# A change to a kernel

A Trainium2 kernel in raw Bass for eight cores. Each change is traced through the code before it is run; then its result is given, and at the end why.

## The inputs

From the reference program:

~~~python
kernel_name = 'mk_early_fusion_embed_d1_tok_img768_r4_5ec75c'
~~~

The reference program's inputs, by name, type and shape, before any split over the cores:

~~~text
x: float32 [32, 3, 96, 96]
x_txt: int32 [32, 128]
mask_BS_i1_0: int32 [32, 128]
L0_tok_gamma: float32 [3840]
L0_tok_beta: float32 [3840]
L0_tok_W: float32 [3840, 192]
L0_tok_b: float32 [192]
L0_txt_emb_word: float32 [8000, 192]
L0_txt_emb_pos: float32 [1024, 192]
L0_txt_emb_ln_s: float32 [192]
L0_txt_emb_ln_b: float32 [192]
L0_txt_Wq: float32 [4, 192, 192]
L0_txt_bq: float32 [4, 192]
L0_txt_Wk: float32 [4, 192, 192]
L0_txt_bk: float32 [4, 192]
L0_txt_Wv: float32 [4, 192, 192]
L0_txt_bv: float32 [4, 192]
L0_txt_Wo: float32 [4, 192, 192]
L0_txt_bo: float32 [4, 192]
L0_txt_ln1_s: float32 [4, 192]
L0_txt_ln1_b: float32 [4, 192]
L0_txt_W1: float32 [4, 192, 768]
L0_txt_b1: float32 [4, 768]
L0_txt_W2: float32 [4, 768, 192]
L0_txt_b2: float32 [4, 192]
L0_txt_ln2_s: float32 [4, 192]
L0_txt_ln2_b: float32 [4, 192]
L0_attn_Wi: float32 [192, 384]
L0_attn_bi: float32 [384]
L0_attn_Wconv: float32 [192, 4]
L0_attn_bconv: float32 [192]
L0_attn_Wdt: float32 [192, 192]
L0_attn_bdt: float32 [192]
L0_attn_WB: float32 [192, 3072]
L0_attn_bB: float32 [3072]
L0_attn_WC: float32 [192, 3072]
L0_attn_bC: float32 [3072]
L0_attn_A_log: float32 [192, 16]
L0_attn_D: float32 [192]
L0_attn_Wo: float32 [192, 192]
L0_attn_bo: float32 [192]
L0_ffn_slot_params: float32 [192, 8, 4]
L0_ffn_scale: float32 []
L0_ffn_W_down: float32 [8, 192, 24]
L0_ffn_b_down: float32 [8, 24]
L0_ffn_W_up: float32 [8, 24, 192]
L0_ffn_b_up: float32 [8, 192]
~~~

## The kernel

This version passes the check below. Parts that the changes do not touch are left out, as marked.

~~~python
from contextlib import ExitStack
import math
import numpy as np
import concourse.bass as bass
from concourse import mybir
ALU = mybir.AluOpType
ACT = mybir.ActivationFunctionType
AX = mybir.AxisListType
F32 = mybir.dt.float32
BF16 = mybir.dt.bfloat16
F16 = mybir.dt.float16
I32 = mybir.dt.int32
P = 128
D = 192
# ... lines 15 to 18 left out
S = 128
# ... lines 20 to 46 left out
class TextWeights:
# ... lines 48 to 99 left out
    def attn_high(self, act, l):
        act.wait_ge(self.attn_loaded, 16 * (self.N_FIRST_ATTN + self.N_ATTN * l))
        w, scalar = self.qkv[:, l % 2], self.nc.scalar
        scalar.mul(w[:, 0], self.qkv_raw[:, 0], W_SCALE)
        scalar.mul(w[:, 2], self.qkv_raw[:, 1], W_SCALE)
        scalar.mul(self.qkv_high3[:], self.qkv_raw[:, 2], self.low_scale[:, 0:1]).then_inc(self.attn_high_done, 1)
# ... lines 106 to 113 left out
    def first_attn_high(self, act):
        act.wait_ge(self.attn_loaded, 16 * self.N_FIRST_ATTN)
        w, scalar = self.qkv[:, 0], self.nc.scalar
        scalar.mul(w[:, 0], self.qkv_raw[:, 0], W_SCALE).then_inc(self.attn_scaled, 1)
        scalar.mul(self.qkv_high3[:], self.qkv_raw[:, 2], self.low_scale[:, 0:1]).then_inc(self.attn_scaled, 1)
        scalar.mul(w[0:D1, 2], self.qkv_raw[0:D1, 2], W_SCALE)
        scalar.mul(w[D1:P, 2], self.qkv_raw[0:D1, 2], W_SCALE).then_inc(self.attn_high_done, 1)
# ... lines 121 to 127 left out
    def ffn_high(self, act, l, part):
        w, scalar = self.w1[:, l % 2], self.nc.scalar
        if part == 0:
            act.wait_ge(self.ffn_loaded, 16 * self.N_FFN * (l + 1))
            scalar.mul(w[:, 0], self.w1_raw[:, 0], W_SCALE)
            scalar.mul(w[:, 2], self.w1_raw[:, 1], W_SCALE)
        else:
            scalar.mul(self.w1_high3[:], self.w1_raw[:, 2], self.low_scale[:, 0:1])
            scalar.mul(self.w2[:, l % 2, 0], self.w2_raw[:], W_SCALE).then_inc(self.ffn_high_done, 1)
# ... lines 137 to 146 left out
class SsmWeights:
# ... lines 148 to 159 left out
    def piece(self, i):
        name, w = (("wB", self.wB), ("wC", self.wC))[i // (self.N_PIECES // 2)]
        c = i % (self.N_PIECES // 2) * self.COLUMNS
        return name, w, slice(c, c + self.COLUMNS)
# ... lines 164 to 173 left out
    def make_high(self, act, i, parts=(0, 1, 2)):
        _, w, at = self.piece(i)
        st, scalar = self.stage[:, i % self.N_BUF], self.nc.scalar
        if 0 in parts:
            self.wait_loaded(act, i)
            scalar.mul(w[:, 0, at], st[:, 0], W_SCALE)
        if 1 in parts:
            scalar.mul(w[:, 2, at], st[:, 1], W_SCALE)
        if 2 in parts:
            scalar.mul(self.high[:, i % self.N_BUF], st[:, 2], self.low_scale[:, 0:1]).then_inc(self.high_done, 1)
# ... lines 184 to 191 left out
def text_encoder(nc, io, sem, H, consts, weights, ssm_weights, small, front, key_bias, f_h, image_placed, place_image):
    ident, ident_bf, half, q_scale = (consts[k] for k in ("ident", "ident_bf", "half", "q_scale"))
    with ExitStack() as ctx:
        def sb(name, shape, dt=F32):
            return ctx.enter_context(nc.sbuf_tensor(name, shape, dt))
# ... lines 197 to 216 left out
        shift = sb("shift", [P, 4, 3, S], BF16)
# ... lines 218 to 222 left out
        s_const = sem("txt_constants_set")
# ... lines 224 to 242 left out
        def ffn1_banks(w):
            first, second = ((5, 0), (1, 2), (3, 4), (1, 2))[w % B]
            return bank[first][:, 0:512], bank[second][:, 0:256]
# ... lines 246 to 249 left out
        with nc.Block() as block:
            @block.sync
            def _(sp):
# ... lines 253 to 265 left out
                sp.wait_ge(s_const, 3)
# ... lines 267 to 281 left out
            def _(pe):
# ... lines 283 to 333 left out
                def scores(g):
# ... lines 335 to 340 left out
                    for r in range(4):
                        if g and r % 2 == 0:
                            pe.wait_ge(s_exp, 2 * (g - 1) + r // 2 + 1)
                        nc.tensor.matmul(bank[r][:, 0:3 * S].rearrange("p (i s) -> p i s", i=3), ident_bf[:],
                                         key_bias[:, u:u + 1, :].to_broadcast([P, 3, S]), start=True, stop=True)
                    for r0 in (0, 2):
                        for i in range(3):
                            for r in (r0, r0 + 1):
                                at = slice(32 * ROW_GROUP[r], 32 * ROW_GROUP[r] + 32)
                                last = nc.tensor.matmul(bank[r][:, i * S:(i + 1) * S], q16[at, g % 2, i, :], k16[at, g % 2, 0, i, :],
                                                        start=False, stop=True, skip_group_check=True)
                        last.then_inc(s_sc, 1)
                def scores_by_key(g, r0):
                    pe.wait_ge(s_ke, g + 1)
                    pe.wait_ge(s_qv, g + 1)
                    for r in (r0, r0 + 1):
                        pe.wait_ge(s_shift, 4 * g + r + 1)
                        for i in range(3):
                            nc.tensor.matmul(bank[r][:, i * S:(i + 1) * S], shift[:, r, i, :], ident_bf[:], start=(i == 0), stop=True,
                                             skip_group_check=True)
                    for i in range(3):
                        for part in range(2):
                            for r in (r0, r0 + 1):
                                at = slice(32 * ROW_GROUP[r], 32 * ROW_GROUP[r] + 32)
                                last = nc.tensor.matmul(bank[r][:, i * S:(i + 1) * S], k16[at, g % 2, part, i, :], q_valid[at, g % 2, i, :],
                                                        start=False, stop=(part == 1), skip_group_check=True)
                    last.then_inc(s_scT, 1)
                def outputs(g):
# ... lines 369 to 375 left out
                    nc.tensor.matmul(bank[6][:, 2 * S:4 * S].rearrange("p (t s) -> p t s", t=2), ones_row[:],
                                     pad_row[:, u:u + 1].to_broadcast([1, 2, S]), start=True, stop=True)
                    for den, tile in ((0, 0), (1, 0), (None, 1)):
                        for odd in range(2):
                            for c in range(4):
# ... lines 381 to 385 left out
                                at = slice(DH * odd, DH * odd + 2 * DH)
                                out = bank[6][32 * c:32 * (c + 1), (2 * sums + tile) * S:(2 * sums + tile + 1) * S]
                                last = nc.tensor.matmul(out, ones_v[:, at] if sums else v_sb[:, g % 2, pair, at], probsT[:, r, i, :],
                                                        start=False, stop=(odd == 1), skip_group_check=True)
# ... lines 390 to 438 left out
                def keep_busy(l, n, copied=B):
                    pe.wait_ge(s_ke, B * l + copied)
                    for _ in range(n):
                        nc.tensor.matmul(bank[5][:], weights.qkv[:, l % 2, 0, 0:P], weights.qkv[:, l % 2, 0, 0:512], start=True, stop=True)
                def rows_without_keys():
                    for u in range(B):
                        pe.wait_ge(s_nk, 2)
                        last = nc.tensor.matmul(bank[0][:, u * S:(u + 1) * S], no_key[:, u:u + 1].to_broadcast([P, P]), ident_bf[:],
# ... lines 447 to 456 left out
                for l in range(L):
# ... lines 458 to 462 left out
                    if l == 0:
                        keep_busy(l, 8, 2)
                    scores_by_key(g, 0)
                    scores_by_key(g, 2)
                    for u in range(B - 1):
# ... lines 468 to 471 left out
                        else:
                            ffn_x_transposed(g)
                            keep_busy(l, 4)
# ... lines 475 to 503 left out
                    else:
                        keep_busy(l, 4)
                        ffn2(g + 3)
                        keep_busy(l, 11)
                        pe.wait_ge(f_g, 2 * (g + 2) + 2)
                        front.to_channels(pe, 0, bank[3], bank[4])
                        keep_busy(l, 4)
            @block.scalar
            def _(act):
# ... lines 513 to 519 left out
                def x_high(n):
# ... lines 521 to 524 left out
                    nc.scalar.copy(xT16[0:D1, n % 2, 2:4, :],
                                   bank[7][0:D1, S:2 * S].unsqueeze(1).to_broadcast([D1, 2, S])).then_inc(s_xh, 1)
                def copy_v(g, b, pairs):
                    n = pairs.stop - pairs.start
                    return nc.scalar.mul(v_sb[:, g % 2, pairs, :].rearrange("p n (b e) -> p n b e", e=DH)[:, :, 0:3:2, :],
                                         b[:, 3 * S:3 * S + 2 * DH * n].rearrange("p (n b e) -> p n b e", b=2, e=DH), 1.0 / W_SCALE)
                def high_kv(g):
# ... lines 532 to 535 left out
                    nc.scalar.mul(k16[:, g % 2, 0].rearrange("p t s -> p (t s)"), bank[5][:, 0:3 * S], 1.0 / W_SCALE)
                    copy_v(g, bank[5], slice(0, 4)).then_inc(s_kh, 1)
                def high_qv(g):
# ... lines 539 to 541 left out
                    nc.scalar.mul(q_masked[:].rearrange("p t s -> p (t s)"), bank[4][:, 0:3 * S], q_scale[:, 0:1])
                    copy_v(g, bank[4], slice(4, 6)).then_inc(s_qh, 1)
# ... lines 544 to 567 left out
                act.wait_ge(s_const, 1)
                x_high(0)
                act.wait_ge(s_const, 2)
# ... lines 571 to 632 left out
            def _(dve):
# ... lines 634 to 642 left out
                def halves_q(g):
# ... lines 644 to 650 left out
                    nc.vector.tensor_tensor(q_valid[:, g % 2], q16[:, g % 2], valid[:, g % B:g % B + 1, :].to_broadcast([P, 3, S]),
# ... lines 652 to 829 left out
            def _(pool):
# ... lines 831 to 847 left out
                    l, u = divmod(w, B)
                    if u == 0:
                        weights.wait_ffn_rows(pool, l)
                    pool.wait_ge(s_h, w + 1)
                    nc.gpsimd.tensor_tensor(h_b2[:, u, :], H[:, u, :], weights.b2_rows[:, l % 2], ALU.add).then_inc(s_hb, 1)
                def shifts(g, r0):
                    pool.wait_ge(s_max, 2 * g + r0 // 2 + 1)
                    if g:
                        pool.wait_ge(s_scT, 2 * (g - 1) + r0 // 2 + 1)
                    for r in (r0, r0 + 1):
                        nc.gpsimd.tensor_tensor(shift[:, r], key_bias[:, g % B:g % B + 1, :].to_broadcast([P, 3, S]),
                                                neg_max[:, r].unsqueeze(2).to_broadcast([P, 3, S]), ALU.add).then_inc(s_shift, 1)
                nc.gpsimd.memset(xT16[:, :, 3], 1.0).then_inc(s_const, 1)
                nc.gpsimd.memset(v_sb[:], 0.0)
                for at, value in ((slice(0, DH), 1.0), (slice(DH, 2 * DH), 0.0), (slice(2 * DH, 3 * DH), 1.0)):
                    last = nc.gpsimd.memset(ones_v[:, at], value)
                last.then_inc(s_const, 1)
                for l in range(L):
                    g = l * B
                    shifts(g, 0)
                    shifts(g, 2)
                    if l == 0:
                        pool.wait_ge(image_placed, 16 * B)
                        nc.gpsimd.memset(ssm_weights.stage[:, :, 2], 0.0).then_inc(s_const, 1)
                    if l:
                        ffn_rstd(g - 1)
                    if l == 1:
                        small.setup_pool(pool)
                    if l + 1 == L:
                        front.constants(pool)
                    for u in range(B - 1):
                        shifts(g + u + 1, 0)
                        shifts(g + u + 1, 2)
                        if u:
                            attention_rstd(g + u - 1)
                        if u:
                            h_plus_b2(g + u - 1)
                    attention_rstd(g + LAST - 1)
                    h_plus_b2(g + LAST - 1)
                    attention_rstd(g + LAST)
                    h_plus_b2(g + LAST)
                    for u in range(B - 1):
                        ffn_rstd(g + u)
                    if l + 1 == L:
                        ffn_rstd(g + LAST)
def text_layout(x):
    def with_bias(w, b):
        return np.concatenate([w, b[:, None, :]], axis=1)
    wq = with_bias(x["L0_txt_Wq"], x["L0_txt_bq"])
    wk = with_bias(x["L0_txt_Wk"], x["L0_txt_bk"])
    wv = with_bias(x["L0_txt_Wv"], x["L0_txt_bv"])
    wq_tiles = np.zeros((L, D + 1, 3 * P), np.float32)
    wk_tiles = np.zeros((L, D + 1, 3 * P), np.float32)
    for r in range(4):
        for i, h in enumerate(HEADS_OF_GROUP[r]):
            for a in (i * P + 32 * ROW_GROUP[r], i * P + 32 * ROW_GROUP[r] + DH):
                wq_tiles[:, :, a:a + DH] = wq[:, :, DH * h:DH * h + DH]
                wk_tiles[:, :, a:a + DH] = wk[:, :, DH * h:DH * h + DH]
    wo = with_bias(x["L0_txt_Wo"], x["L0_txt_bo"])
    return dict(
        q_scale=np.where(np.arange(P) % 32 < DH, 0.0, Q_SCALE).astype(np.float32)[:, None],
        emb=x["L0_txt_emb_word"], pos=x["L0_txt_emb_pos"][:S],
        emb_ln_s=x["L0_txt_emb_ln_s"], emb_ln_b=x["L0_txt_emb_ln_b"],
        wqkv=np.concatenate([wq_tiles, wk_tiles, wv], axis=2), wo=wo,
        w1=with_bias(x["L0_txt_W1"], x["L0_txt_b1"]), w2=x["L0_txt_W2"], b2=x["L0_txt_b2"],
        ln1_s=x["L0_txt_ln1_s"], ln1_b=x["L0_txt_ln1_b"], ln2_s=x["L0_txt_ln2_s"], ln2_b=x["L0_txt_ln2_b"],
    )
PD = 16 * 16 * 15
WF = 3 * 18 * 18
CH = 108
NCH = WF // CH
N_TILES = 2
TOK_ROWS = B * N_IMG // N_TILES
def patch_embedding(nc, io, sem, H, H_img, consts, weights, small, key_bias, f_h, s_back):
    ident, half, band, q_scale = consts["ident"], consts["half"], consts["band"], consts["q_scale"]
    R = TOK_ROWS
    with ExitStack() as ctx:
        def sb(name, shape, dt=F32):
            return ctx.enter_context(nc.sbuf_tensor(name, shape, dt, side="right"))
        xw = sb("tok_x", [R, N_TILES, WF])
# ... lines 928 to 934 stand in the diff
        ids = sb("ids", [P, B], I32)
        ids_f = sb("ids_f", [P, 3, B])
        rows_of = sb("rows_of", [P, B], I32)
        const_rows = sb("tok_const", [P, D])
        xc = sb("tok_xc", [R, N_TILES, WF])
        xm = sb("tok_xm", [R, N_TILES, WF])
        junk = sb("tok_junk", [R, WF])
        xT = sb("tok_xT", [CH, N_TILES, NCH, R])
        neg_mean = sb("tok_neg_mean", [R, N_TILES])
        var = sb("tok_var", [R, N_TILES])
        var_eps = sb("tok_var_eps", [R, N_TILES])
        rstd = sb("tok_rstd", [R, N_TILES])
# ... lines 947 to 952 stand in the diff
        s_x, s_w = sem("tok_x_loaded"), sem("tok_w_loaded")
        s_gw, s_const = sem("tok_w_steps"), sem("tok_const_ready")
        s_ids, s_rows, s_gath = sem("txt_ids_loaded"), sem("txt_row_steps"), sem("txt_rows_gathered")
        s_cp = sem("tok_const_product")
        s_xc, s_xm, s_var, s_rs = sem("tok_centred"), sem("tok_weighted"), sem("tok_var"), sem("tok_rstd")
        s_vp = sem("tok_var_sum")
        s_T, s_xT, s_mm, s_out = sem("tok_T"), sem("tok_xT"), sem("tok_mm"), sem("tok_out")
        s_junk = sem("tok_junk")
        pos = sb("pos", [P, D])
        emb_stats, emb_mv = sb("emb_stats", [P, B, 6]), sb("emb_mv", [P, B, 2])
        emb_var, emb_rstd = sb("emb_var", [P, B]), sb("emb_rstd", [P, B])
        s_mask, s_dve = sem("rows_loaded"), sem("txt_dve_steps")
        s_band, s_key = sem("band_made"), sem("key_row_made")
        s_spread, s_mult = sem("rows_spread"), sem("tok_mult_copied")
        s_id = sem("identity_loaded")
        s_var_e, s_rstd_e, s_zero = sem("txt_emb_var"), sem("txt_emb_rstd"), sem("txt_raw_zeroed")
        def over(ap):
            return ap.unsqueeze(1).to_broadcast([P, B, D])
        def place_image(sp):
            for t in range(N_TILES):
                sp.wait_ge(s_out, t + 1)
                for i in range(B // N_TILES):
                    sp.dma_start(H_img[:, t * B // N_TILES + i, :], tok_out[i * N_IMG:(i + 1) * N_IMG, t, :]).then_inc(s_back, 16)
        with nc.Block() as block:
            @block.sync
            def _(sp):
                sp.dma_start(ids[:], io["ids"]).then_inc(s_ids, 16)
                sp.dma_start(xw[:], io["tok_x"]).then_inc(s_x, 16)
                sp.dma_start(mult_row[:].rearrange("a h w -> a (h w)"), io["tok_mult"].unsqueeze(0)).then_inc(s_mask, 16)
                sp.dma_start(mask_row[:], io["mask"].unsqueeze(0)).then_inc(s_mask, 16)
                sp.dma_start(emb_rows[:, 0], io["emb_ln_s"].unsqueeze(0)).then_inc(s_mask, 16)
                sp.dma_start(emb_rows[:, 1], io["emb_ln_b"].unsqueeze(0)).then_inc(s_mask, 16)
                sp.dma_start(consts["ident"][:], io["ident"]).then_inc(s_id, 16)
                sp.dma_start(consts["band_f"][:], io["band"]).then_inc(s_id, 16)
                sp.dma_start(g5[:], io["tok_g5"]).then_inc(s_w, 16)
                sp.dma_start(b5[:], io["tok_b5"]).then_inc(s_w, 16)
                sp.dma_start(b_row[:], io["tok_b"]).then_inc(s_w, 16)
                sp.dma_start(pos[:], io["pos"]).then_inc(s_w, 16)
                sp.dma_start(q_scale[:], io["q_scale"]).then_inc(s_w, 16)
                for shift in range(5):
                    sp.dma_start(w5[:, shift], io["tok_w5"][:, shift]).then_inc(s_w5[shift], 16)
                sp.wait_ge(s_zero, 1)
                weights.load_first_attn(sp)
                weights.load_attn_rows(sp, 0)
                weights.load_ffn(sp, 0)
                weights.load_ffn_rows(sp, 0)
                small.load_early(sp)
            @block.vector
            def _(dve):
# ... lines 1002 to 1007 stand in the diff
                nc.vector.memset(weights.low_scale[:D1], W_SCALE)
                nc.vector.memset(weights.low_scale[D1:96], 0.0)
                nc.vector.memset(weights.low_scale[96:], W_SCALE).then_inc(s_zero, 1)
                V = io["emb"].shape[0]
                dve.wait_ge(s_ids, 16)
                nc.vector.tensor_copy(ids_f[:, 0, :], ids[:]).then_inc(s_rows, 1)
                dve.wait_ge(s_rows, 1)
                nc.vector.tensor_scalar(ids_f[:, 1, :], ids_f[:, 0, :], 0.0, float(V), ALU.is_lt, ALU.mult).then_inc(s_rows, 1)
                dve.wait_ge(s_rows, 2)
                nc.vector.tensor_tensor(ids_f[:, 2, :], ids_f[:, 0, :], ids_f[:, 1, :], ALU.add).then_inc(s_rows, 1)
                dve.wait_ge(s_rows, 3)
                nc.vector.tensor_scalar(rows_of[:], ids_f[:, 2, :], 0.0, float(V - 1), ALU.max, ALU.min).then_inc(s_rows, 1)
                dve.wait_ge(s_mask, 64)
                nc.vector.tensor_scalar(key_row[:], mask_row[:], 0.0, MASKED, ALU.is_le, ALU.mult).then_inc(s_key, 1)
                dve.wait_ge(s_x, 16)
                dve.wait_ge(s_mult, 1)
                for k in range(N_TILES):
                    if k:
                        dve.wait_ge(s_junk, k)
                    nc.vector.tensor_tensor_reduce(junk[:], xw[:, k], mult[:], -1.0 / PD, 0.0,
                                                   ALU.mult, ALU.add, neg_mean[:, k:k + 1]).then_inc(s_junk, 1)
                dve.wait_ge(s_junk, N_TILES)
                for k in range(N_TILES):
                    dve.wait_ge(s_xm, k + 1)
                    if k:
                        dve.wait_ge(s_vp, k)
                    nc.vector.tensor_tensor_reduce(junk[:], xc[:, k], xm[:, k], 1.0 / PD, 0.0,
                                                   ALU.mult, ALU.add, var[:, k:k + 1]).then_inc(s_vp, 1)
                    dve.wait_ge(s_vp, k + 1)
                    nc.vector.tensor_scalar(var_eps[:, k:k + 1], var[:, k:k + 1], EPS, None, ALU.add).then_inc(s_var, 1)
                dve.wait_ge(s_gath, 16 * B)
                dve.wait_ge(s_w, 80)
                nc.vector.tensor_tensor(H[:], H[:], over(pos[:]), ALU.add).then_inc(s_dve, 1)
                dve.wait_ge(s_dve, 1)
                for b in range(B):
                    last = nc.vector.bn_stats(emb_stats[:, b, :], H[:, b, :])
                last.then_inc(s_dve, 1)
                dve.wait_ge(s_dve, 2)
                for b in range(B):
                    last = nc.vector.bn_aggr(emb_mv[:, b, :], emb_stats[:, b, :])
                last.then_inc(s_dve, 1)
                dve.wait_ge(s_dve, 3)
                nc.vector.tensor_scalar(emb_var[:], emb_mv[:, :, 1], EPS_TXT, None, ALU.add).then_inc(s_var_e, 1)
                dve.wait_ge(s_spread, 3)
                dve.wait_ge(s_band, 1)
                nc.vector.tensor_tensor(key_bias[:], tb[6][:].rearrange("p (b s) -> p b s", b=B), band[:].unsqueeze(1).to_broadcast([P, B, S]), ALU.min)
                dve.wait_ge(s_rstd_e, 1)
                for b in range(B):
                    last = nc.vector.tensor_scalar(H[:, b, :], H[:, b, :], emb_mv[:, b, 0:1], emb_rstd[:, b:b + 1], ALU.subtract, ALU.mult)
                last.then_inc(s_dve, 1)
                dve.wait_ge(s_dve, 4)
# ... lines 1059 to 1065 stand in the diff
                        last = nc.vector.scalar_tensor_tensor(w_eff[:, c, :], w5[:, s, c, :], g5[:, s, c:c + 1], w_eff[:, c, :], ALU.mult, ALU.add)
                        if s == 4:
# ... lines 1068 to 1078 stand in the diff
                    nc.vector.scalar_tensor_tensor(tok_out[:, k, :], tb[3 + k][0:R, 0:D], rstd[:, k:k + 1], const_rows[0:R],
                                                   ALU.mult, ALU.add).then_inc(s_out, 1)
            @block.scalar
            def _(act):
                load_table(nc, EXP_AND_LN)
                act.wait_ge(s_spread, 1)
                for i in range(2):
                    last = nc.scalar.copy(mult[:, i * WF // 2:(i + 1) * WF // 2], tb[3 + i][0:R, 0:WF // 2])
                last.then_inc(s_mult, 1)
                for k in range(N_TILES):
                    act.wait_ge(s_junk, k + 1)
                    nc.scalar.activation(xc[:, k], xw[:, k], ACT.Identity, bias=neg_mean[:, k:k + 1]).then_inc(s_xc, 1)
                for k in range(N_TILES):
                    for q in range(3):
                        c, n = 4 * q, min(4, NCH - 4 * q)
                        act.wait_ge(s_T, 3 * k + q + 1)
                        nc.scalar.copy(xT[:, k, c:c + n, :],
                                       tb[q][0:CH, 0:n * P].rearrange("p (c n) -> p c n", c=n)[:, :, 0:R]).then_inc(s_xT, 1)
                act.wait_ge(s_id, 32)
                nc.scalar.copy(band[:], consts["band_f"][:]).then_inc(s_band, 1)
                nc.scalar.copy(consts["ident_bf"][:], ident[:])
# ... lines 1100 to 1108 stand in the diff
            def _(pool):
                pool.wait_ge(s_rows, 4)
                for b in range(B):
                    nc.gpsimd.indirect_dma_start(
                        out=H[:, b, :], out_offset=None, in_=io["emb"],
                        in_offset=bass.IndirectOffsetOnAxis(ap=rows_of[:, b:b + 1], axis=0)).then_inc(s_gath, 16)
                for k in range(N_TILES):
                    pool.wait_ge(s_xc, k + 1)
                    nc.gpsimd.tensor_tensor(xm[:, k], xc[:, k], mult[:], ALU.mult).then_inc(s_xm, 1)
                pool.wait_ge(s_var_e, 1)
                pool.wait_ge(s_zero, 1)
                nc.gpsimd.tensor_tensor(emb_rstd[:], emb_var[:], half[:].to_broadcast([P, B]), ALU.pow).then_inc(s_rstd_e, 1)
                for k in range(N_TILES):
                    pool.wait_ge(s_var, k + 1)
                    nc.gpsimd.tensor_tensor(rstd[:, k:k + 1], var_eps[:, k:k + 1], half[0:R], ALU.pow).then_inc(s_rs, 1)
            @block.tensor
            def _(pe):
                def keep_busy(n):
                    for _ in range(n):
                        nc.tensor.matmul(tb[0][:], warm[:, 0:P], warm[:], start=True, stop=True)
                pe.wait_ge(s_mask, 64)
                pe.wait_ge(s_zero, 1)
                for i in range(2):
                    last = nc.tensor.matmul(tb[3 + i][0:R, 0:WF // 2], ones[0:1, 0:R], mult_row[:, i, :], start=True, stop=True)
                last.then_inc(s_spread, 1)
                nc.tensor.matmul(tb[7][:, 0:2 * D], ones[0:1, :], emb_rows[:].rearrange("a h w -> a (h w)"), start=True, stop=True).then_inc(s_spread, 1)
                pe.wait_ge(s_key, 1)
                nc.tensor.matmul(tb[6][:], ones_bf[:], key_row[:], start=True, stop=True).then_inc(s_spread, 1)
                for k in range(N_TILES):
                    pe.wait_ge(s_xc, k + 1)
                    pe.wait_ge(s_id, 32)
                    for c in range(NCH):
                        if c % 4 == 0 and k:
                            pe.wait_ge(s_xT, 3 * (k - 1) + c // 4 + 1)
                        last = nc.tensor.transpose(tb[c // 4][0:CH, (c % 4) * P:(c % 4) * P + R], xc[:, k, c * CH:(c + 1) * CH], ident[0:R, 0:R])
                        if c in (3, 7, 8):
# ... lines 1145 to 1164 stand in the diff
    def spread(a):
        n = a.shape[1]
        a = a.reshape(16, 16, 5, 3, n)
        out = np.zeros((5, 3, 18, 18, n), np.float32)
        for s, (dy, dx) in enumerate(SHIFTS):
            out[s, :, dy:dy + 16, dx:dx + 16] = a[:, :, s].transpose(2, 0, 1, 3)
        return np.ascontiguousarray(out.reshape(5, NCH, CH, n).transpose(2, 0, 1, 3))
    mult = np.zeros((3, 18, 18), np.float32)
    for dy, dx in SHIFTS:
        mult[:, dy:dy + 16, dx:dx + 16] += 1
    return dict(tok_w5=spread(x["L0_tok_W"]), tok_g5=spread(x["L0_tok_gamma"][:, None])[..., 0],
                tok_b5=spread(x["L0_tok_beta"][:, None])[..., 0], tok_b=x["L0_tok_b"][None], tok_mult=mult.reshape(-1))
def core_layout(x, core):
    mine = slice(core * B, (core + 1) * B)
    padded = np.zeros((B, 3, 98, 98), np.float32)
    padded[:, :, 1:97, 1:97] = x["x"][mine]
    windows = np.stack([padded[:, :, 16 * h:16 * h + 18, 16 * w:16 * w + 18] for h in range(6) for w in range(6)], axis=1)
    return dict(tok_x=windows.reshape(N_TILES, TOK_ROWS, WF).transpose(1, 0, 2),
                ids=x["x_txt"][mine].T, mask=x["mask_BS_i1_0"][mine].reshape(-1))
class Steps:
    def __init__(self, engine, semaphore, per, j):
        self.engine, self.semaphore, self.per, self.j, self.n = engine, semaphore, per, j, 0
    def done(self, instruction):
        self.n += 1
        instruction.then_inc(self.semaphore, 1)
        return self.n
    def wait(self, n=None):
        self.engine.wait_ge(self.semaphore, self.per * self.j + (self.n if n is None else n))
EXPERT_ROWS = 32
EXPERTS_PER_CHUNK = P // EXPERT_ROWS
N_CHUNKS = NE // EXPERTS_PER_CHUNK
NPAIR = B // 2
W2T = 2 * T
UNITS = 3 * NS // 2
UNIT_ORDER = [*range(UNITS - 4), UNITS - 3, UNITS - 2, UNITS - 4, UNITS - 1]
class SmallWeights:
    def __init__(self, nc, sb, sem, io):
        self.nc, self.io = nc, io
        self.wi0, self.wi1 = sb("wi0", [P, 4 * P]), sb("wi1", [D1 + 1, 4 * P])
        self.wdt0, self.wdt1 = sb("wdt0", [P, 2 * P]), sb("wdt1", [D1 + 1, 2 * P])
        self.wso0, self.wso1, self.bso = sb("wso0", [P, D]), sb("wso1", [P, D]), sb("bso", [P, D])
        self.wconv = sb("wconv", [P, 2, KC + 2])
        self.wd0, self.wd1 = sb("wd0", [P, NE * EXPERT_ROWS]), sb("wd1", [D1 + 1, NE * EXPERT_ROWS])
        self.wu = sb("wu", [P, N_CHUNKS, D])
        self.a_log, self.a_neg = sb("a_log", [P, UNITS]), sb("a_neg", [P, UNITS])
        self.raw0, self.raw1 = sb("raw0", [P, SLOTS]), sb("raw1", [D1, SLOTS])
        self.slots0, self.slots1 = sb("slots0", [P, SLOTS]), sb("slots1", [D1, SLOTS])
        self.scale = sb("slot_scale", [P, 1])
        self.sq = sb("slot_squares", [P, 2, SLOTS])
        self.nrm = sb("slot_norms", [P, 4, 2, NP_])
        self.half4 = sb("half4", [P, 2, 4])
        self.l_s, self.l_w = sem("slots_loaded"), sem("ssm_weights_loaded")
        self.z_v, self.z_p, self.z_a, self.z_set = sem("setup_dve"), sem("setup_pool"), sem("setup_act"), sem("setup_zeroed")
    def load_early(self, sp):
        io = self.io
        for dst, src in ((self.raw0[:], io["slot_params"][0:P]), (self.raw1[:], io["slot_params"][P:D]),
                         (self.scale[:], io["slot_scale"].partition_broadcast(P)), (self.a_log[:], io["a_log"])):
            sp.dma_start(dst, src).then_inc(self.l_s, 16)
    def load_late(self, sp):
        io = self.io
        for dst, src in ((self.wconv[:], io["wconv"]), (self.wi0[:], io["wi"][0:P]), (self.wi1[:], io["wi"][P:D + 1]),
                         (self.wdt0[:], io["wdt"][0:P]), (self.wdt1[:], io["wdt"][P:D + 1]),
                         (self.wso0[:], io["wso"][0:P]), (self.wso1[:], io["wso"][P:2 * P]), (self.bso[:], io["bso"][0].partition_broadcast(P)),
                         (self.wd0[:], io["wd"][0:P]), (self.wd1[:], io["wd"][P:D + 1]), (self.wu[:], io["wu"])):
            sp.dma_start(dst, src).then_inc(self.l_w, 16)
    def wait_late(self, sp):
        sp.wait_ge(self.l_w, 16 * 11)
    def setup_act(self, act):
        act.wait_ge(self.l_s, 64)
        self.nc.scalar.activation(self.a_neg[:], self.a_log[:], ACT.Exp).then_inc(self.z_a, 1)
    def setup_dve(self, dve):
        vector, sq, nrm, z_v = self.nc.vector, self.sq, self.nrm, self.z_v
        vector.memset(self.half4[:, 0, :], -0.5)
        vector.memset(self.half4[:, 1, :], 0.5)
        vector.memset(sq[:], 0.0).then_inc(self.z_set, 1)
        dve.wait_ge(self.z_set, 1)
        dve.wait_ge(self.l_s, 64)
        for c, (raw, r) in enumerate(((self.raw0, P), (self.raw1, D1))):
            vector.tensor_tensor(sq[0:r, c], raw[:], raw[:], ALU.mult).then_inc(z_v, 1)
        dve.wait_ge(z_v, 2)
# ... lines 1245 to 1247 left out
    def setup_slots(self, dve):
# ... lines 1249 to 1254 left out
        for c, (raw, slots, r) in enumerate(((self.raw0, self.slots0, P), (self.raw1, self.slots1, D1))):
            vector.scalar_tensor_tensor(slots[:].rearrange("p (n q) -> p n q", n=NE), raw[:].rearrange("p (n q) -> p n q", n=NE),
                                        self.scale[0:r, 0:1], nrm[0:r, 3, c].unsqueeze(1).to_broadcast([r, NE, NP_]), ALU.mult, ALU.mult)
    def setup_pool(self, pool):
        pool.wait_ge(self.z_v, 3)
        self.nc.gpsimd.tensor_tensor(self.nrm[:, 1], self.nrm[:, 0], self.half4[:, 1, 0:1].unsqueeze(2).to_broadcast([P, 2, NP_]),
                                     ALU.pow).then_inc(self.z_p, 1)
class PairFront:
    def __init__(self, nc, sem, H, H_img, ident, raw, raw_free):
# ... lines 1264 to 1275 left out
        self.s_T, self.s_xT, self.s_agg, self.s_set = (sem("front_" + n) for n in ("T", "xT", "aggregated", "constants"))
# ... lines 1277 to 1336 left out
def ssm_and_slots(nc, io, sem, H, H_img, consts, ssm_weights, small, front):
# ... lines 1338 to 1341 left out
    with ExitStack() as ctx:
        def sb(name, shape, dt=F32):
            return ctx.enter_context(nc.sbuf_tensor(name, shape, dt))
# ... lines 1345 to 1356 left out
        def block_of(e):
            row = EXPERT_ROWS * (e % EXPERTS_PER_CHUNK)
            return row, e // EXPERTS_PER_CHUNK, slice(NP_ * e, NP_ * (e + 1))
        pb = [ctx.enter_context(nc.psum_tensor(f"bank{i}", [P, 512], F32)) for i in range(8)]
        with ExitStack() as tmp:
# ... lines 1362 to 1397 left out
            with nc.Block() as block:
# ... lines 1399 to 1405 left out
                def _(pe):
                    def one_tile(tile, bank, w0, w1, c0, x0, x1, done):
                        at = slice(c0 + tile * P, c0 + (tile + 1) * P)
# ... lines 1409 to 1415 left out
                    def keep_busy(bank, n):
                        for _ in range(n):
                            nc.tensor.matmul(bank[:], wB[:, 0, 0:P], wB[:, 0, 0:512], start=True, stop=True)
# ... lines 1419 to 1427 left out
                        one_tile(tile, pb[DT_BANK + tile], wdt0, wdt1, 0, uc[:, j, 0].rearrange("p s t -> p (s t)"), uc1[:, j], F["D"])
# ... lines 1429 to 1443 left out
                    def slot_means():
                        for k, (rows, slots) in enumerate(((P, slots0), (D1, slots1))):
                            last = nc.tensor.matmul(pb[1][:, 0:SLOTS], half4[0:rows, 1, 0:1].to_broadcast([rows, P]), slots[:],
# ... lines 1447 to 1461 left out
                    def tail_factor_rows(j):
                        pe.wait_ge(bd, BD * j + 3)
                        for i in range(4):
                            c, r = (i % 2) * T + (N_IMG if i < 2 else 0), (P if i < 2 else N_IMG)
                            last = nc.tensor.matmul(pb[6][0:SLOTS, c:c + r], sm[0:r, 7, i:i + 1].to_broadcast([r, SLOTS]), ident[0:r, 0:r],
# ... lines 1467 to 1495 left out
                    def outputs():
                        pe.wait_ge(x_ye, 1)
                        pe.wait_ge(K["ct"], NPAIR)
                        for b in range(B):
                            at = slice(SLOTS * b, SLOTS * (b + 1))
                            nc.tensor.matmul(pb[b][:, D:2 * D], c_all[at, N_IMG:T], y_slots[at, :], start=True, stop=True).then_inc(o_mm, 1)
                        for b in range(B):
                            at = slice(SLOTS * b, SLOTS * (b + 1))
# ... lines 1504 to 1524 left out
                    def back_x(j):
# ... lines 1526 to 1529 left out
                        for s in range(2):
                            for m, (lo, hi) in enumerate(((0, P), (P, D))):
# ... lines 1532 to 1534 left out
                                if s + m < 2:
                                    keep_busy(pb[3], 1)
                        last.then_inc(K["x"], 1)
                    def scan_steps(j, first, last_pair):
# ... lines 1539 to 1542 left out
                        for n in range(UNITS):
                            m = UNITS * j + n
                            if n in back and not first:
                                back[n][0](j - 1, *back[n][1:])
                            if n in pieces and first:
# ... lines 1548 to 1553 left out
                            if last_pair and n in fill:
                                keep_busy(pb[7], fill[n])
# ... lines 1556 to 1575 left out
                    keep_busy(pb[3], 2)
                    tail_T(NPAIR - 1)
                    keep_busy(pb[3], 4)
# ... lines 1579 to 1582 left out
                    keep_busy(pb[3], 2)
                    tail_d_transposed(NPAIR - 1)
                    keep_busy(pb[3], 2)
# ... lines 1586 to 1588 left out
                    keep_busy(pb[3], 2)
                    experts_y()
                    keep_busy(pb[3], 1)
                    outputs()
                @block.scalar
                def _(act):
# ... lines 1595 to 1599 left out
                    def front_skip(j):
                        act.wait_ge(F["conv"], j + 1)
                        for seg in range(2):
                            last = nc.scalar.mul(y[:, j, seg].rearrange("p (s t) -> p s t", s=2), uc[:, j, seg], wconv[:, seg, KC + 1:KC + 2])
# ... lines 1604 to 1693 left out
                    def scan_steps(j, first, last_pair):
# ... lines 1695 to 1697 left out
                        for n in range(UNITS):
# ... lines 1699 to 1705 left out
                            if n in back and not first:
                                back[n](j - 1)
                            if n in pieces and first:
# ... lines 1709 to 1740 left out
                def _(dve):
# ... lines 1742 to 1810 left out
                    def back_max(j):
# ... lines 1812 to 1818 left out
                        nc.vector.tensor_tensor(cexp[:, 0], logits, cmax[:, 0, :].unsqueeze(2).to_broadcast([P, 4, SLOTS]),
                                                ALU.subtract).then_inc(K["mx"], 1)
                    def back_softmax(j):
# ... lines 1822 to 1833 left out
                        nc.vector.tensor_tensor(cexp[:, 2], cexp[:, 1], cmax[:, 2, :].unsqueeze(2).to_broadcast([P, 4, SLOTS]), ALU.mult)
                        st.wait()
                        nc.vector.tensor_tensor(dexp[:, 1, :].rearrange("p (s t) -> p s t", s=2), dview,
                                                dmax[:, 2, :].unsqueeze(2).to_broadcast([SLOTS, 2, T]), ALU.mult).then_inc(K["cd"], 1)
# ... lines 1838 to 1844 left out
                    def tail_max_c(j):
# ... lines 1846 to 1851 left out
                        nc.vector.tensor_tensor(cexp[:, 0], logits, cmax[:, 0, :].unsqueeze(2).to_broadcast([P, 4, SLOTS]),
                                                ALU.subtract).then_inc(K["mx"], 1)
                    def tail_softmax_d(j):
# ... lines 1855 to 1863 left out
                        nc.vector.tensor_tensor(dexp[:, 1, :].rearrange("p (s t) -> p s t", s=2), dview,
                                                dmax[:, 2, :].unsqueeze(2).to_broadcast([SLOTS, 2, T]), ALU.mult).then_inc(K["cd"], 1)
                    def tail_softmax_c(j):
# ... lines 1867 to 1874 left out
                        nc.vector.tensor_tensor(cexp[:, 2], cexp[:, 1], cmax[:, 2, :].unsqueeze(2).to_broadcast([P, 4, SLOTS]), ALU.mult).then_inc(K["cd"], 1)
# ... lines 1876 to 1906 left out
                    def scan_steps(j, first, last_pair):
# ... lines 1908 to 1911 left out
                        for n in range(UNITS):
# ... lines 1913 to 1924 left out
                            if n in back and not first:
# ... lines 1926 to 1928 left out
                            if first and n == 0:
# ... lines 1930 to 1966 left out
                def _(pool):
# ... lines 1968 to 1972 left out
                    def scan_steps(j, first, last_pair):
# ... lines 1974 to 2022 left out
        def sb(name, shape, dt=F32):
            return ctx.enter_context(nc.sbuf_tensor(name, shape, dt))
# ... lines 2025 to 2069 left out
~~~

## The check

Each version is built for the chip and then run in the instruction-level simulator with its race detector on. The run must end, and the outputs must be finite and agree with the reference within bounds. A version can fail by a data race, a semaphore race, a deadlock, NaN or inf, wrong values, a read of memory that it has not written, or a refusal by the build. The simulator fills memory that was never written with NaN and refuses most reads of bytes that still belong to an earlier tile.

## Change 1, to the kernel above

~~~diff
--- before.py
+++ after.py
@@ -928,7 +928,8 @@
         w5 = sb("tok_w5", [CH, 5, NCH, D])
         g5 = sb("tok_g5", [CH, 5, NCH])
         b5 = sb("tok_b5", [CH, 5, NCH])
-        w_eff = sb("tok_w_eff", [CH, NCH, D])
+        w_eff, w_one = sb("tok_w_eff", [CH, NCH, D]), sb("tok_w_one", [CH, NCH, D])
+        const_parts = sb("tok_const_parts", [P, D])
         mult = sb("tok_mult", [R, WF])
         ones = sb("tok_ones", [CH, P])
         b_row = sb("tok_b", [1, D])
@@ -947,6 +948,7 @@
         tok_out = sb("tok_out", [R, N_TILES, D])
         mult_row, emb_rows = sb("tok_mult_row", [1, 2, WF // 2]), sb("emb_rows", [1, 2, D])
         mask_row, key_row = sb("mask_row", [1, B * S], I32), sb("key_row", [1, B * S], BF16)
+        group_share = sb("tok_group_share", [P, 1])
         ones_bf, warm = sb("tok_ones_bf", [1, P], BF16), sb("tok_warm", [P, 512], F16)
         tb = [ctx.enter_context(nc.psum_tensor(f"tok_bank{i}", [P, 512], F32)) for i in range(8)]
         s_w5 = [sem(f"tok_w5_loaded{shift}") for shift in range(5)]
@@ -1002,6 +1004,7 @@
                 nc.vector.memset(ones[:], 1.0)
                 nc.vector.memset(ones_bf[:], 1.0)
                 nc.vector.memset(warm[:], 1.0)
+                nc.vector.memset(group_share[:], 1.0 / 32)
                 nc.vector.memset(half[:], -0.5)
                 nc.vector.memset(weights.w1_raw[:, 2], 0.0)
                 nc.vector.memset(weights.qkv_raw[:, 2], 0.0)
@@ -1059,7 +1062,7 @@
                 nc.vector.tensor_tensor(H[:], H[:], over(tb[7][:, 0:D]), ALU.mult).then_inc(s_dve, 1)
                 dve.wait_ge(s_dve, 5)
                 nc.vector.tensor_tensor(H[:], H[:], over(tb[7][:, D:2 * D]), ALU.add).then_inc(f_h, B)
-                for s in range(1, 5):
+                for s in range(2, 5):
                     dve.wait_ge(s_w5[s], 16)
                     dve.wait_ge(s_gw, s)
                     for c in range(NCH):
@@ -1068,11 +1071,13 @@
                             last.then_inc(s_gw, 1)
                     if s < 4:
                         last.then_inc(s_gw, 1)
+                dve.wait_ge(s_cp, 1)
+                nc.vector.tensor_copy(const_parts[:], tb[5][:, 0:D]).then_inc(s_const, 1)
                 weights.first_attn_low(dve, 0)
                 weights.first_attn_low(dve, 1)
-                dve.wait_ge(s_cp, 1)
-                nc.vector.tensor_copy(const_rows[:], tb[5][:, 0:D]).then_inc(s_const, 1)
-                dve.wait_ge(s_const, 1)
+                dve.wait_ge(s_cp, 2)
+                nc.vector.tensor_copy(const_rows[:], tb[5][:, D:2 * D]).then_inc(s_const, 1)
+                dve.wait_ge(s_const, 2)
                 for k in range(N_TILES):
                     dve.wait_ge(s_mm, k + 1)
                     dve.wait_ge(s_rs, k + 1)
@@ -1100,9 +1105,11 @@
                 nc.scalar.copy(consts["ident_h"][:], ident[:])
                 act.wait_ge(s_w, 80)
                 act.wait_ge(s_w5[0], 16)
-                for c in range(NCH):
-                    last = nc.scalar.mul(w_eff[:, c, :], w5[:, 0, c, :], g5[:, 0, c:c + 1])
-                last.then_inc(s_gw, 1)
+                for shift, w in ((0, w_eff), (1, w_one)):
+                    act.wait_ge(s_w5[shift], 16)
+                    for c in range(NCH):
+                        last = nc.scalar.mul(w[:, c, :], w5[:, shift, c, :], g5[:, shift, c:c + 1])
+                    last.then_inc(s_gw, 1)
                 act.wait_ge(s_zero, 1)
                 weights.first_attn_high(act)
             @block.gpsimd
@@ -1145,20 +1152,36 @@
                             last.then_inc(s_T, 1)
                 pe.wait_ge(s_w, 80)
                 pe.wait_ge(s_xT, 3 * N_TILES)
-                for i in range(5 * NCH):
-                    if i % NCH == 0:
-                        keep_busy(5)
-                        pe.wait_ge(s_w5[i // NCH], 16)
-                    nc.tensor.matmul(tb[5][:, 0:D], b5[:, i // NCH, i % NCH:i % NCH + 1].to_broadcast([CH, P]), w5[:, i // NCH, i % NCH, :],
-                                     start=(i == 0), stop=False)
-                nc.tensor.matmul(tb[5][:, 0:D], ones[0:1, :], b_row[:], start=False, stop=True).then_inc(s_cp, 1)
-                keep_busy(4)
-                for c in range(NCH):
-                    pe.wait_ge(s_gw, 4 + c + 1)
-                    for k in range(N_TILES):
-                        last = nc.tensor.matmul(tb[3 + k][0:R, 0:D], xT[:, k, c, :], w_eff[:, c, :], start=(c == 0), stop=(c == NCH - 1))
-                        if c == NCH - 1:
-                            last.then_inc(s_mm, 1)
+                def constant_row(shift):
+                    for c in range(NCH):
+                        i = shift * NCH + c
+                        group = slice(32 * (i % 4), 32 * (i % 4) + 32)
+                        last = nc.tensor.matmul(tb[5][group, 0:D], b5[:, shift, c:c + 1].to_broadcast([CH, 32]), w5[:, shift, c, :],
+                                                start=(i < 4), stop=(i >= 5 * NCH - 4), skip_group_check=True)
+                    return last
+                def patch_products(w, first, last_w):
+                    for c in range(NCH):
+                        if last_w:
+                            pe.wait_ge(s_gw, 5 + c + 1)
+                        for k in range(N_TILES):
+                            last = nc.tensor.matmul(tb[3 + k][0:R, 0:D], xT[:, k, c, :], w[:, c, :], start=(first and c == 0),
+                                                    stop=(last_w and c == NCH - 1))
+                            if last_w and c == NCH - 1:
+                                last.then_inc(s_mm, 1)
+                for shift in range(4):
+                    keep_busy(5)
+                    pe.wait_ge(s_w5[shift], 16)
+                    constant_row(shift)
+                    if shift == 1:
+                        pe.wait_ge(s_gw, 2)
+                        patch_products(w_one, True, False)
+                keep_busy(5)
+                pe.wait_ge(s_w5[4], 16)
+                constant_row(4).then_inc(s_cp, 1)
+                patch_products(w_eff, False, True)
+                pe.wait_ge(s_const, 1)
+                nc.tensor.matmul(tb[5][:, D:2 * D], group_share[:].to_broadcast([P, P]), const_parts[:], start=True, stop=False)
+                nc.tensor.matmul(tb[5][:, D:2 * D], ones[0:1, :], b_row[:], start=False, stop=True).then_inc(s_cp, 1)
         return place_image
 SHIFTS = [(1, 1), (1, 0), (1, 2), (0, 1), (2, 1)]
 def tok_layout(x):
~~~

### Trace

**Step 1. The diff in order.**
- Allocations: `w_one` [CH, NCH, D] beside `w_eff`, and `const_parts` [P, D], both fp32 in SBUF.
- `group_share` [P, 1] fp32 in SBUF.
- Vector preamble: a memset of `group_share` to 1/32.
- Vector: the fold loop into `w_eff` starts at `s = 2` instead of 1. Its waits are on `s_w5[s]` and `s_gw`.
- Vector: a wait on `s_cp` 1 and a copy of `tb[5][:, 0:D]` to `const_parts` come before `first_attn_low`. Then follow a wait on `s_cp` 2, a copy of `tb[5][:, D:2 * D]` to `const_rows`, and a wait on `s_const` 2.
- Scalar: one scaling loop becomes two, for `w_eff` (shift 0) and `w_one` (shift 1), each ending in one `s_gw` increment.
- Tensor: `constant_row` uses four column groups of `tb[5]`. `patch_products` accumulates `w_one` and then `w_eff` in `tb[3]` and `tb[4]`. A last pair of products writes `tb[5][:, D:2 * D]`. The waits on `s_gw` become 2 and `5 + c + 1`.

**Step 2. New buffers and their first writers.** `group_share` is written by the vector memset before the memset of `low_scale` that carries `s_zero`. Its reader on the tensor queue comes after `pe.wait_ge(s_const, 1)`, whose increment sits on a later vector instruction. The tensor queue had also passed `pe.wait_ge(s_zero, 1)`. `const_parts` is written whole, [P, D], from `tb[5]`, and that copy carries the `s_const` increment. `w_one` is written for all c by ScalarE before the second `s_gw` increment. Growth per partition is 9·192·4 = 6912 bytes, plus 768, plus a few. The total in SBUF cannot be formed, because many allocations are left out.

**Step 3. Is the four-group sum in `tb[5]` sound?** With CH = 108 and WF = 972, NCH = 9, so there are 45 products. i = 0..3 start quadrants 0..3, and i = 41..44 stop quadrants 1, 2, 3, 0. The Trainium skill's PSUM page says that a starting product clears bits over the bank for the quadrants it writes, so each of the four starts touches only its own quadrant. Each output starts at partition 0, 32, 64 or 96, with a stationary operand of 32 columns. The reduction with 1/32 weights over 128 partitions gives 32·(sum of the four groups)/32, the full sum. The later start in columns D..2D clears bits for the whole bank, but the group sums are already copied and never accumulated again. The values hold.

**Step 4. Do VectorE and TensorE meet in `tb[5]`?** `constant_row(4).then_inc(s_cp, 1)` sits on the last product, i = 44. Matmuls complete in program order by the skill's TensorE page, so all 45 have landed when VectorE passes `dve.wait_ge(s_cp, 1)`. Between that increment and `pe.wait_ge(s_const, 1)` the tensor queue writes only banks 3 and 4. The next write to bank 5 waits for the copy. The second copy waits for `s_cp` 2. Nothing overlaps here.

**Step 5. Banks 3 and 4.** ScalarE reads them for `mult`, and that read increments `s_mult`. VectorE waits on it before the `s_junk` increments, ScalarE waits on those before `s_xc`, and the tensor queue waits on `s_xc`. The first `w_one` products therefore come after the reads. They start at `first and c == 0`. The `w_eff` pass has `first=False`, so it adds. No other start in these banks lies between, since `keep_busy` writes `tb[0]`, which is free after `pe.wait_ge(s_xT, 3 * N_TILES)`.

**Step 6. Who increments `s_gw`, and how often?** Every line of this function that names it is printed.
- ScalarE: `for shift, w in ((0, w_eff), (1, w_one))` increments once per shift. The value becomes 1, then 2.
- VectorE, s = 2: `dve.wait_ge(s_gw, s)` needs 2 and is met. Inside, `if s == 4` is false. After the loop, `if s < 4: last.then_inc(s_gw, 1)` gives 3.
- VectorE, s = 3: it needs 3. The trip ends with 4.
- VectorE, s = 4: it needs 4. Each of the nine c increments, giving 5, 6, …, 13. `if s < 4` is false.

The final value is 2 + 1 + 1 + 9 = 13. In the earlier version the sum was 1 + 3 + 9 = 13 as well: one increment moved from VectorE to ScalarE and the total did not grow.

**Step 7. What does the tensor queue ask of `s_gw`?** The wait `pe.wait_ge(s_gw, 2)` before `w_one` is met by the two ScalarE increments; VectorE cannot supply one of them, since its own first wait needs 2. In the last pass, `pe.wait_ge(s_gw, 5 + c + 1)` asks as follows:
- c = 0: 6, which arrives when VectorE has finished c = 1.
- c = 4: 10, which arrives after c = 5.
- c = 7: 13, the last value that ever arrives.
- c = 8: 14.

The old threshold was `4 + c + 1`, at most 13. Could anything supply a fourteenth increment? The Pool block names only `s_xm`, `s_rstd_e`, `s_rs` and `s_gath`, the sync block names none of it, and `s_gw` is a local name not passed to the weight helpers. The wait for 14 is never met.

**Step 8. What stops as a result.** The tensor queue stays at c = 8 of `patch_products(w_eff, False, True)`, so neither `s_mm` increment, which sits on c = 8, is issued. The closing products with the second `s_cp` increment lie behind it. VectorE passes `s_cp` 1, copies `const_parts`, runs `first_attn_low`, then stands at `dve.wait_ge(s_cp, 2)`. The `tok_out` writes and their `s_out` increments never run, and the block cannot end.

**Step 9. Does anything fail earlier?** The accumulation into `w_eff` for s = 2 starts after ScalarE's second increment, which follows the `w_eff` writes on the same queue. `w_one` is only read after `s_gw` 2. `act.wait_ge(s_w5[shift], 16)` covers both shifts, and shifts 2 to 4 keep VectorE's own wait. No race is found on the way.

**Step 10. Weighing.** The off-by-one threshold is certain on every schedule: 14 is asked and 13 is all that can be given. A refusal for space cannot be ruled out, but no printed line shows it. The forecast is that the run hangs in the patch embedding, with TensorE on `s_gw` and VectorE on `s_cp`.

Verdict before the run: it deadlocks (chance of passing: 2 in 100).

### Result

The version deadlocked.

~~~text
DeadlockException: Deadlock detected!
simulate(): machine quiescent with 22 timeline(s) still parked — deadlock:
  Core 0: PE is stuck at I-440 (Matmult, kernel.py:1167): tok_w_steps (Sem132) is 13 and must be >= 14. Everything found on this core that adds to it has run; DVE I-189 (TensorScalarPtr, kernel.py:1069) is the last in program order.
  Core 0: PL is stuck at I-459 (EventSemaphore, just before kernel.py:860): barrier_Pool_Activation_PE_DVE_SP_gather (Sem96) is 2 and must be >= 4. ACT I-5982 (Drain, just after kernel.py:1347) would add 1, but comes 476 instructions after I-451, where ACT is stuck; 9 more instructions would add to it.
  Core 0: DVE is stuck at I-197 (TensorCopy, kernel.py:1079): tok_const_product (Sem137) is 1 and must be >= 2. PE I-444 (Matmult, kernel.py:1184) would add 1, but comes 3 instructions after I-440, where PE is stuck.
  Core 0: ACT is stuck at I-451 (EventSemaphore, just before kernel.py:524): barrier_Pool_Activati
~~~

## Trying a fix

Steps 6 and 7 found this: PE's `tok_w_steps` (`s_gw`) at 13, asked for 14, is `5 + c + 1` at c = 8. DVE's `tok_const_product` at 1 of 2 is step 8. The message is cut at ACT. Chunk c needs `4 + c + 1`.

~~~diff
--- before.py
+++ after.py
@@ -1163,5 +1163,5 @@
                     for c in range(NCH):
                         if last_w:
-                            pe.wait_ge(s_gw, 5 + c + 1)
+                            pe.wait_ge(s_gw, 4 + c + 1)
                         for k in range(N_TILES):
                             last = nc.tensor.matmul(tb[3 + k][0:R, 0:D], xT[:, k, c, :], w[:, c, :], start=(first and c == 0),
~~~

VectorE reaches 4 after shift 3 and 5 + c after chunk c of shift 4, so each product waits for exactly its finished chunk, up to 13. No allocation or other count changes. The closing products in `tb[5]` and the copy of `const_rows` now run for the first time; their waits and the 1/32 sum check out. A hidden fault there or in left-out lines is the remaining risk, and it is small. Chance of passing: 94 in 100.

The patched version failed with a data race.

~~~text
RaceCondition: Single-core race (core 0)
WRITE(probsT) without proper synchronization with prior op READ(tok_out) that updates tok_rows_placed to 16, but this WRITE only waited on tok_rows_placed >= 0. The prior op is SDMA packets on HWDGE queue of SP (qSPDynamicHW) engines 0,1,2,3,4,5,6,7,8,9,10,11 (#40 on engine 0).
Prior Instruction I-465 :  SP DMACopy wait:S[tok_out]>=1 out=[dt.float32@H_img_set:[[768, 36], [1, 192]]] in=[dt.float32@tok_out_set:[[384, 36], [1, 192]]] queue=qSPDynamicHW mode=Copy oob_is_err=True cce_op=AluOpType.bypass single_packet=False ant_dge_precooked=False  update:S[tok_rows_placed]+=16
Current Instruction I-4026 : ACT Activation wait:S[scoresT_done]>=1 out=[dt.float32@probsT_set:[[1536, 128], [1, 768]]] in=[dt.float32@txt_scores_set:[[2048, 128], [512, 2], [1, 384]], 0, 1, 0] func=ActivationFunctionType.Exp  update:S[exp_done]++1
~~~

### A second try, on top of the first

The first fault is gone: the run left the patch embedding, and a fault the hang had hidden shows. I-465 is a copy of `place_image`, reading `tok_out` after `s_out` 1; I-4026 is ScalarE's `Exp` into `probsT`, which waits for no count of `tok_rows_placed`. Likely the two share bytes, since `tok_out` has been released by then. Change 1 put `w_one` (9·192·4 = 6912 bytes per partition) and `const_parts` (768) before `tok_out` among the `side="right"` tensors, so it likely slid 7680 bytes towards the left-side tensors. A repair must keep that late-read tensor clear. Allocating both after `tok_out` restores its passing address; a wait before `probsT` would sit among left-out lines. `group_share` already stands after it.

~~~diff
--- before.py
+++ after.py
@@ -929,6 +929,5 @@
         g5 = sb("tok_g5", [CH, 5, NCH])
         b5 = sb("tok_b5", [CH, 5, NCH])
-        w_eff, w_one = sb("tok_w_eff", [CH, NCH, D]), sb("tok_w_one", [CH, NCH, D])
-        const_parts = sb("tok_const_parts", [P, D])
+        w_eff = sb("tok_w_eff", [CH, NCH, D])
         mult = sb("tok_mult", [R, WF])
         ones = sb("tok_ones", [CH, P])
@@ -949,4 +948,5 @@
         mult_row, emb_rows = sb("tok_mult_row", [1, 2, WF // 2]), sb("emb_rows", [1, 2, D])
         mask_row, key_row = sb("mask_row", [1, B * S], I32), sb("key_row", [1, B * S], BF16)
+        w_one, const_parts = sb("tok_w_one", [CH, NCH, D]), sb("tok_const_parts", [P, D])
         group_share = sb("tok_group_share", [P, 1])
         ones_bf, warm = sb("tok_ones_bf", [1, P], BF16), sb("tok_warm", [P, 512], F16)
~~~

The tensors allocated before `tok_out` are again those of the passing kernel, so its bytes should be too, and the late copies meet only what they met there. The total is unchanged and already built. The tensors after it move, but the printed lines use them only inside the patch block. The risk is that the right side is not filled in program order, or that a left-out line uses one later. Chance of passing: 90 in 100.

The patched version passed the check.

The run confirms both repairs together; the patched version was not run on a chip. The patch cures the fault, and gives up no overlap and no part of the change. The allocation of `probsT` is in left-out lines and the allocator is not printed, so the address account is a guess, marked likely. The patch adds no wait between the copies out of `tok_out` and the `probsT` write, so their safety still rests on the addresses; moving `w_one` or `const_parts` alone was not tested. A wait on `image_placed` before ScalarE's first `Exp` could serve too, with more order.

## Why change 1 failed

Deadlock: a wait is met only if the increments reach its threshold, by the code of `wait_ge` and `then_inc`. Before the change, `4 + c + 1` matched VectorE's count after chunk c. The move of shift 1 from VectorE to ScalarE left the total and the place of that increment in the chain unchanged, so the thresholds of the last pass should not have risen. A chip would hang too by the same count (not run).

Race: the end of a tensor's `with` scope frees its bytes but orders nothing. The `place_image` copies still read `tok_out` after `patch_embedding` has returned, and their own count on `s_back` says when they have finished. Any later writer of those bytes must be ordered after the copies, for which a wait on that count serves, or the bytes must not be shared. The printed Pool line `pool.wait_ge(image_placed, 16 * B)` likely guards one such writer. The `probsT` write had no such wait, so before the change likely only the address kept it clear. Allocating 7680 bytes ahead of `tok_out` likely took that away; the passing run after the allocations alone were moved bears this out.

The trace in hindsight. The forecast of a deadlock was right, and steps 6, 7 and 8 decided it.

One false wording, in step 7: "the Pool block names only `s_xm`, `s_rstd_e`, `s_rs` and `s_gath`". Those four are what it increments; it also names `s_rows`, `s_xc`, `s_var_e`, `s_zero` and `s_var` in waits. The conclusion stands, since none of them is `s_gw`.

Step 2 weighed the new buffers only by their first writers and their size. It did not ask what they displace: `tok_out` is read by DMAs after the function has returned. Step 9 looked for earlier faults only, so the race behind the hang stayed unseen until the threshold was mended. The first try's forecast named a hidden fault as a small risk, and it was there.

Step 10 left a refusal for space open; the simulator ran, so the build accepted this version, and the patched version as well.

To carry over. When steps of a semaphore chain move from one engine to another, recount all increments and compare the total with the largest wait at the last loop trip; a moved increment leaves the total unchanged, and also the thresholds of later waits as long as it keeps its place in the chain before them. When a change adds buffers, also ask which tensors allocated after them are still read once their scope has ended, and what now shares their bytes.
